# A change to a kernel

A Trainium2 kernel in raw Bass. Each change is traced through the code before it is run; then its result is given, and at the end why.

## The inputs

From the reference program:

~~~python
kernel_name = 'mk_adj_ffn_d2_adj_r2_13e86f'
~~~

The reference program's inputs, by name, type and shape:

~~~text
x: float32 [128, 128, 128]
adj: int32 [128, 128]
L0_gnn_W: float32 [128, 128]
L0_gnn_a: float32 [256, 1]
L0_ffn_gamma: float32 [128]
L0_ffn_beta: float32 [128]
L0_ffn_Wr: float32 [128, 8]
L0_ffn_br: float32 [8]
L0_ffn_W1: float32 [8, 128, 256]
L0_ffn_b1: float32 [8, 256]
L0_ffn_W2: float32 [8, 256, 128]
L0_ffn_b2: float32 [8, 128]
L1_gnn_W: float32 [128, 128]
L1_gnn_a: float32 [256, 1]
L1_ffn_router_w: float32 [32, 128]
L1_ffn_router_b: float32 [32]
L1_ffn_W1: float32 [32, 128, 32]
L1_ffn_b1: float32 [32, 32]
L1_ffn_W2: float32 [32, 32, 128]
L1_ffn_b2: float32 [32, 128]
~~~

## The kernel

This version passes the check below. Parts that the changes do not touch are left out, as marked.

~~~python
from contextlib import ExitStack
import concourse.bass as bass
from concourse import mybir
F32 = mybir.dt.float32
BF16 = mybir.dt.bfloat16
I32 = mybir.dt.int32
U32 = mybir.dt.uint32
ALU = mybir.AluOpType
ACT = mybir.ActivationFunctionType
AX = mybir.AxisListType
P = 128
NGRAPH = 128
G = 4
T = G * P
NG = NGRAPH // G
NTOK = NGRAPH * P
E0, H0 = 8, 256
E1, H1 = 32, 32
EPS = 1e-5
SLOPE = (0.2, 0.01)
MASKED = -(2.0 ** 100)
REGION = NTOK + 2 * P
NB = (E0 * (E0 - 1) // 2, E1)
NTILE = (NTOK // P + NB[0] - 1, NTOK // P + NB[1])
QUADS = NTILE[1] // 4
DUMMY = (NB[0] // 2 * REGION, NB[1] // 2 * REGION)
ROW = 132
WLO, WHI, RS, ID = 128, 129, 130, 131
NOWHERE = 1 << 20
EW = H0 + 2
PW = 2 * EW
VW = H1 + 1 + P
XW = P + 1
TWOS = [(t, 2) for t in range(0, NTILE[0] - 1, 2)] + [(t, 1) for t in range(NTILE[0] // 2 * 2, NTILE[0])]
OF_TILE = [(j, t - a) for j, (a, k) in enumerate(TWOS) for t in range(a, a + k)]
NX, NS, ND = 7, 10, 4
BATCH = ([(0, 2), (2, 2)] + [(4 * b, 4) for b in range(1, NG // 4 - 1)] + [(NG - 4, 2), (NG - 2, 2)],
         [(2 * b, 2) for b in range(NG // 2)])
ORDER = [(l * NG + g, k) for l in range(2) for g, k in BATCH[l]]
OF_GROUP = {g + d: b for b, (g, k) in enumerate(ORDER) for d in range(k)}
LAST = {g + k - 1: b for b, (g, k) in enumerate(ORDER)}
def parts(b):
    g, k = ORDER[b]
    i = g % NG + k - 1 + 6
    if k < 4:
        return i, i, i, i + 1
    return (i, i + 1, i + 2, i + 3) if i < NG - 1 else (i, i + 1, i + 1, i + 2)
PART = [[{parts(b)[p]: b for b in range(len(ORDER)) if ORDER[b][0] // NG == l} for p in range(4)] for l in range(2)]
RB = 4 * G
LOGITS = (T - G * E0, T - G * E1)
def program(nc, x, adj, W_0, a_0, gamma, beta, Wr, br, W1_0, b1_0, W2_0, b2_0,
            W_1, a_1, rw, rb, W1_1, b1_1, W2_1, b2_1, out):
    with ExitStack() as ctx:
        def sb(name, shape, dt=F32):
            return ctx.enter_context(nc.sbuf_tensor(name, shape, dt))
        sems = {}
        def sem(name):
            if name not in sems:
                sems[name] = ctx.enter_context(nc.semaphore(name))
            return sems[name]
        def after(eng, name, n, per=1, k=None):
            if n >= 0:
                eng.wait_ge(sem(name), per * n + (per if k is None else k))
        bank = [ctx.enter_context(nc.psum_tensor(f"bank{i}", [P, T], F32)) for i in range(8)]
        TP, XP, HB, SM = bank[0], bank[1], bank[4], bank[7]
        SB, AB = bank[2:4], bank[5:7]
        xs0 = nc.dram_tensor("xs0", [DUMMY[0] + P, ROW], F32, kind="Internal").ap()
        xs1 = nc.dram_tensor("xs1", [DUMMY[1] + P, ROW], F32, kind="Internal").ap()
        xs = (xs0, xs1)
        x2d = nc.dram_tensor("x2d", [NTOK, XW], F32, kind="Internal").ap()
        vpd = nc.dram_tensor("vpd", [E1 * P, VW], F32, kind="Internal").ap()
        wpd = nc.dram_tensor("wpd", [NB[0] * P, PW], F32, kind="Internal").ap()
        orow = out.rearrange("g t f -> (g t) f")
        xg = (x.rearrange("(n g) t f -> n t g f", g=G), x2d.rearrange("(n g t) f -> n t g f", g=G, t=P))
        ident = sb("ident", [P, P])
        identb = sb("identb", [P, P], BF16)
        onesb = sb("onesb", [P, P], BF16)
        below = sb("below", [P, P], BF16)
        sel96 = sb("sel96", [96, P], BF16)
        cmat = sb("cmat", [P, P])
        eps = sb("eps", [P, 2, 2 * G])
        neghalf = sb("neghalf", [P, 2 * G])
        mask = [sb(f"mask{l}", [P, P], BF16) for l in range(2)]
        wraw = [sb(f"wraw{l}", [P, P + 2]) for l in range(2)]
        wcat = [sb(f"wcat{l}", [P, P]) for l in range(2)]
        wa1 = [sb(f"wa1_{l}", [P, P]) for l in range(2)]
        wa2 = [sb(f"wa2_{l}", [P, P]) for l in range(2)]
        gcol = sb("gcol", [P, 1])
        gk = sb("gk", [P, 1])
        bcol = sb("bcol", [P, 1])
        b1row = sb("b1row", [E0 * 2, P])
        b1t = sb("b1t", [E0 * 2, P])
        bdiag = sb("bdiag", [P, E0 * 2, E0 * 2])
        wr_sb = sb("wr_sb", [P, E0])
        wrg = sb("wrg", [P, E0])
        wrc = [sb("wrc0", [P, E0]), sb("wrc1", [P, E1])]
        cl = [sb("cl0", [P, E0]), sb("cl1", [P, E1])]
        brrow = sb("brrow", [P, E0])
        rw_row = sb("rw_row", [E1, P])
        rwT = sb("rwT", [P, E1])
        w1c = sb("w1c", [P, E0, EW])
        w2s = sb("w2s", [P, E0 * H0])
        b2s = sb("b2s", [96, E0, H0], BF16)
        vt = sb("vt", [P, E1, VW])
        revi = sb("revi", [P, E1], I32)
        rev = [sb("rev0", [P, E0]), sb("rev1", [P, E1])]
        iotai = sb("iotai", [P, E1 + 1], I32)
        iota = sb("iota", [P, E1 + 1])
        tcoli = sb("tcoli", [P, 2], I32)
        tcol = sb("tcol", [P, 2])
        regi = sb("regi", [P, E1 // 2], I32)
        regf = sb("regf", [P, E1 // 2])
        first = [sb(f"first{l}", [P, NB[l] // 2, 2]) for l in range(2)]
        sgn = sb("sgn", [P, E1 // 2, 2])
        shift = sb("shift", [P, E1 // 2, 2])
        pad = sb("pad", [P, ROW])
        xb = [sb(f"xb{s}", [P, G, XW]) for s in range(NX)]
        xs_ = sb("xs_", [P, G, P])
        xT = sb("xT", [P, T])
        x1T = sb("x1T", [P, T])
        st = {k: sb(f"st{k}", [P, G, 6]) for k in "AC"}
        mv = sb("mv", [P, 2, G, 2])
        ve = sb("ve", [P, 2 * G])
        rstd = [sb(f"rstd{s}", [P, 2 * G]) for s in range(2)]
        hg = [sb(f"hg{s}", [P, T]) for s in range(3)]
        nmax = sb("nmax", [P, G])
        nm = sb("nm", [P, G])
        p1 = sb("p1", [P, G, P])
        p2 = sb("p2", [P, G, P])
        pm = sb("pm", [P, G, P])
        pt = sb("pt", [P, T])
        rsum = sb("rsum", [P, G])
        rinv = [sb(f"rinv{s}", [P, G]) for s in range(3)]
        ee = sb("ee", [P, G, P])
        rl = sb("rl", [P, G, P])
        qq = sb("qq", [P, G, P])
        stag = [sb(f"stag{s}", [P, G, ROW]) for s in range(NS)]
        lgb = sb("lgb", [P, 2 * G * E1])
        lg = sb("lg", [P, 2 * G * E1])
        la = sb("la", [P, 2 * G * E1])
        lk = sb("lk", [P, 2 * G * E1])
        ma = sb("ma", [P, RB])
        mb = sb("mb", [P, RB])
        k1 = sb("k1", [P, RB])
        k2 = sb("k2", [P, RB])
        sd = sb("sd", [P, RB])
        hd = sb("hd", [P, RB])
        th = sb("th", [P, RB])
        ka = sb("ka", [P, RB])
        kb = sb("kb", [P, RB])
        kc = sb("kc", [P, RB])
        pid = sb("pid", [P, RB])
        oh = sb("oh", [P, RB * NB[0]], BF16)
        base = [sb(f"base{s}", [P, E1]) for s in range(2)]
        pos = sb("pos", [P, RB * NB[0]])
        posoh = sb("posoh", [P, RB * NB[0]])
        dst = [sb(f"dst{s}", [P, RB], U32) for s in range(ND)]
        cnt = sb("cnt", [P, E1])
        cnti = sb("cnti", [P, E1], I32)
        ntsh = sb("ntsh", [P, E1], I32)
        cum = [sb(f"cum{s}", [P, 2 * E1]) for s in range(2)]
        ge = sb("ge", [P, 2, E1])
        gc = sb("gc", [P, 2, E1])
        bk = sb("bk", [P, 2])
        start = sb("start", [P, 2])
        off = sb("off", [P, 2])
        ohb = sb("ohb", [P, 2, E1])
        rb_ = sb("rb_", [P, E1])
        rbs = sb("rbs", [P, 2])
        sgs = sb("sgs", [P, 2])
        ta = sb("ta", [P, 2])
        tb = sb("tb", [P, 2])
        tc = sb("tc", [P, 2])
        td = sb("td", [P, 2])
        fillf = sb("fillf", [P, E1])
        filli = [sb(f"filli{l}", [P, E1], I32) for l in range(2)]
        tabf = [sb(f"tabf{l}", [P, 4, 2]) for l in range(2)]
        tab = [sb(f"tab{l}", [8, P], I32) for l in range(2)]
        hqT = [sb(f"hqT{s}", [H1 + 1, T]) for s in range(2)]
        with ExitStack() as early:
            def raw(name, shape, dt=F32):
                return early.enter_context(nc.sbuf_tensor(name, shape, dt))
            adj_i = raw("adj_i", [P, P], I32)
            adj_f = raw("adj_f", [P, P])
            arow = raw("arow", [P, 2, 2, P])
            wprod = raw("wprod", [P, 2, 2, P])
            w1raw = raw("w1raw", [P, E0 * H0])
            w1g = raw("w1g", [P, E0 * H0])
            b2raw = raw("b2raw", [96, E0 * P])
            b2r = raw("b2r", [96, E0 * P])
            b2h = raw("b2h", [96, E0 * P], BF16)
            v1raw = raw("v1raw", [P, E1 * H1])
        NXI, NW, NO = 20, 6, 10
        with ExitStack() as first_mixture:
            def fm(name, shape):
                return first_mixture.enter_context(nc.sbuf_tensor(name, shape, F32))
            xi = [fm(f"xi{s}", [P, ROW]) for s in range(NXI)]
            wt = [fm(f"wt{s}", [P, PW]) for s in range(NW)]
            xn = [fm(f"xn{s}", [P, P]) for s in range(2)]
            xnT = [fm(f"xnT{s}", [P, P]) for s in range(2)]
            hT = [fm(f"hT{s}", [P, 4, P]) for s in range(2)]
            ya = [fm(f"ya{s}", [P, P]) for s in range(2)]
            ob = fm("ob", [P, NO, XW])
            st2 = [fm(f"st2_{s}", [P, 6]) for s in range(2)]
            mv2 = [fm(f"mv2_{s}", [P, 2, 2]) for s in range(2)]
            ve2 = fm("ve2", [P, 2])
        TX = [bank[0][:, 0:P], bank[1][:, 0:P]]
        HID = [bank[2][:, :].rearrange("p (j s) -> p j s", j=4), bank[3][:, :].rearrange("p (j s) -> p j s", j=4)]
        YB = [bank[4][:, 0:2 * P], bank[5][:, 0:2 * P]]
        NXQ, NOQ, NVQ = 8, 4, 5
        xq = [sb(f"xq{s}", [P, G, ROW]) for s in range(NXQ)]
        xnq = sb("xnq", [P, G, P])
        xnqT = sb("xnqT", [P, T])
        vq = [sb(f"vq{s}", [P, G, VW]) for s in range(NVQ)]
        oq = [sb(f"oq{s}", [P, G, P]) for s in range(NOQ)]
        TQ, HQ, YQ = bank[0], bank[1:3], bank[3:5]
        def numbers(engine, ap, top):
            return nc.values_load_multi_w_load_instructions(
                ap, engines=[engine], min_val=0, max_val=top,
                skip_runtime_bounds_check_because="the table is made from counts of rows")[1]
        def column(engine, l, k, t, top):
            n = min(8, NTILE[l] - t)
            return numbers(engine, tab[l][2 * k + t // P:2 * k + t // P + 1, t % P:t % P + n], top)
        def rows_out(t):
            j = OF_TILE[t][0]
            return sem(f"x2_out{j % 4}"), 16 * sum(TWOS[a][1] for a in range(j % 4, j + 1, 4))
        def g4(t):
            return t[:, :].rearrange("p (g f) -> p g f", g=G)
        block = ctx.enter_context(nc.Block())
        @block.sync
        def _(sp):
            def const(name, dst_, src):
                sp.dma_start(dst_, src).then_inc(sem(name), 16)
            def load(n):
                l, g = divmod(n, NG)
                after(sp, "x1", n - NX)
                sp.dma_start(xb[n % NX][:, :, 0:(P, XW)[l]], xg[l][g]).then_inc(sem(f"x_in{n % NX}"), 16)
            def fills(l, half):
                sp.wait_ge(sem("fill_row"), l + 1)
                for r in numbers(mybir.EngineType.SP, filli[l][0:1, 16 * half:min(16 * half + 16, NB[l])], DUMMY[l] - P):
                    sp.dma_start(xs[l][bass.ds(r, P), :], pad[:, :]).then_inc(sem(f"filled{l}"), 16)
            def scattered(l):
                for s in range(NS):
                    uses = sum(1 for n in range((l + 1) * NG) if n % NS == s)
                    sp.wait_ge(sem(f"scattered{s}"), 16 * G * uses)
                sp.wait_ge(sem(f"filled{l}"), 16 * (NB[l] + 1))
# ... lines 247 to 322 left out
        def _(pool):
# ... lines 324 to 367 left out
            def scatter(n, half):
                l, g = divmod(n, NG)
                s, b = n % NS, OF_GROUP[n]
                after(pool, "dst", b)
                after(pool, "ids", n)
                for q in (2 * half, 2 * half + 1):
                    c = (n - ORDER[b][0]) * G + q
                    pool.indirect_dma_start(out=xs[l], out_offset=bass.IndirectOffsetOnAxis(ap=dst[b % ND][:, c:c + 1], axis=0),
                                            in_=stag[s][:, q, :], in_offset=None).then_inc(sem(f"scattered{s}"), 16)
            def graph_layer(l):
                leave = {}
                step = 0
                for g, k in BATCH[l]:
                    for d in range(k):
                        step = max(step + 1, parts(OF_GROUP[l * NG + g])[3])
# ... lines 383 to 410 left out
        def _(dve):
            links = [0]
            def link(op):
                op.then_inc(sem("link"), 1)
                links[0] += 1
                dve.wait_ge(sem("link"), links[0])
            def stats(k, n, src):
                l, g = divmod(n, NG)
                if k == "A":
                    after(dve, "var_eps", n - 1)
                elif n:
                    after(dve, "var_eps", n + 4)
                for q in range(G):
                    last = dve.bn_stats(st[k][:, q, :], src[:, q, 0:P])
                link(last)
                for q in range(G):
                    last = dve.bn_aggr(mv[:, "AC".index(k), q, :], st[k][:, q, :])
                last.then_inc(sem(f"moments{k}"), 1)
# ... lines 429 to 480 left out
            def second_bias(part):
                v = b2s[:, :, 0:P]
                def e8(t, lo, hi):
                    return t[lo:hi, :].rearrange("p (e d) -> p e d", e=E0)
                if part == 0:
                    dve.wait_ge(sem("b2_in"), 16)
                    link(dve.tensor_scalar(b2r[:, :], b2raw[:, :], -1.0, None, ALU.add))
                    link(dve.tensor_copy(b2h[:, :], b2r[:, :]))
                elif part == 1:
                    dve.tensor_copy(v[0:32, :, :], e8(b2h, 0, 32))
                    link(dve.tensor_tensor(b2raw[:, :], b2r[:, :], b2h[:, :], ALU.subtract))
                elif part == 2:
                    link(dve.tensor_copy(b2h[:, :], b2raw[:, :]))
                    dve.tensor_copy(v[32:64, :, :], e8(b2h, 32, 64))
                else:
                    link(dve.tensor_tensor(b2r[:, :], b2raw[:, :], b2h[:, :], ALU.subtract))
                    dve.tensor_copy(v[64:96, :, :], e8(b2r, 64, 96)).then_inc(sem("b2s"), 1)
            def expert_weights(part):
                if part == 0:
                    dve.wait_ge(sem("w1_in"), 16 * 2)
                    link(dve.memset(bdiag[:, :, :], 0.0))
                    for k in range(E0 * 2):
                        last = dve.tensor_copy(bdiag[:, k, k:k + 1], bcol[:, 0:1])
                    last.then_inc(sem("bdiag"), 1)
                    dve.tensor_scalar(w1g[:, :], w1raw[:, :], gk[:, 0:1], None, ALU.mult).then_inc(sem("w1g"), 1)
                elif part == 1:
                    dve.wait_ge(sem("b1_ps"), 1)
                    dve.tensor_tensor(b1t[:, :], AB[1][0:E0 * 2, 0:P], b1row[:, :], ALU.add).then_inc(sem("b1t"), 1)
                else:
                    dve.wait_ge(sem("b1_ps"), 2)
                    dve.tensor_copy(w1c[:, :, H0:EW], AB[1][:, P:P + E0 * 2].rearrange("p (e c) -> p e c", e=E0)).then_inc(sem("w1c"), 1)
            def weights(n):
                after(dve, "exps", n)
                after(dve, "pt_ps", n - 1)
                after(dve, "er", n - 3)
                for q in range(G):
                    last = dve.scalar_tensor_tensor(pm[:, q, :], p1[:, q, :], 0.0, p2[:, q, :], ALU.max, ALU.max,
                                                    accum_out=rsum[:, q:q + 1])
                last.then_inc(sem("pm"), 1)
                after(dve, "pm", n)
                dve.reciprocal(rinv[n % 3][:, :], rsum[:, :]).then_inc(sem("rinv"), 1)
            def residual(n):
                l = n // NG
                after(dve, "er", n)
                if n >= NS:
                    dve.wait_ge(sem(f"scattered{n % NS}"), 16 * G * (n // NS))
                to = stag[n % NS][:, :, 0:P]
                if l == 0:
                    link(dve.scalar_tensor_tensor(qq[:, :, :], ee[:, :, :], 1.0, xb[n % NX][:, :, 0:P], ALU.min, ALU.add))
                    dve.tensor_tensor(to, qq[:, :, :], rl[:, :, :], ALU.add).then_inc(sem("x1"), 1)
                else:
                    dve.tensor_tensor(to, xb[n % NX][:, :, 0:P], rl[:, :, :], ALU.add).then_inc(sem("x1"), 1)
            def scores(n):
                l = n // NG
                after(dve, "s_ps", n)
                after(dve, "exps", n - 1)
                link(dve.reduce_max(nmax[:, :], g4(SB[n % 2]), AX.X, negate=True))
                dve.scalar_tensor_tensor(nm[:, :], nmax[:, :], SLOPE[l], nmax[:, :], ALU.mult, ALU.min).then_inc(sem("nm"), 1)
            def ge3(t, k, E):
                return t[:, 0:k * G * E].rearrange("p (g e) -> p g e", e=E)
            def logits(n):
                E = (E0, E1)[n // NG]
                g, k = ORDER[OF_GROUP[n]]
                after(dve, "lg_ps", n)
                after(dve, "rstdC", n)
                o = (n - g) * G
                dve.tensor_tensor(ge3(lgb, k, E)[:, o:o + G, :], SM[:, LOGITS[n // NG]:LOGITS[n // NG] + G * E].rearrange("p (g e) -> p g e", g=G),
                                  stag[n % NS][:, :, RS:RS + 1].broadcast_to([P, G, E]), ALU.mult).then_inc(sem("lg"), 1)
            def wide(c, k, E):
                return c[:, 0:k * G].unsqueeze(2).broadcast_to([P, k * G, E])
            def rows(t, k, E):
                return t[:, 0:E].unsqueeze(1).broadcast_to([P, k * G, E])
            def best(src, k, E, r, m, key):
                a, c = ge3(la, k, E), ge3(lk, k, E)
                link(dve.reduce_max(m[:, 0:k * G], src, AX.X))
                link(dve.tensor_tensor(a, src, wide(m, k, E), ALU.is_ge))
                link(dve.tensor_tensor(c, a, rows(r, k, E), ALU.mult))
                link(dve.reduce_max(key[:, 0:k * G], c, AX.X))
            def first0(b, k):
                E = E0
                L = ge3(lg, k, E)
                link(dve.tensor_tensor(L, ge3(lgb, k, E), rows(cl[0], k, E), ALU.add))
                best(L, k, E, rev[0], ma, k1)
            def second0(b, k):
                E = E0
                L = ge3(lg, k, E)
                link(dve.tensor_tensor(ge3(la, k, E), rows(rev[0], k, E), wide(k1, k, E), ALU.is_equal))
                link(dve.scalar_tensor_tensor(L, ge3(la, k, E), -1e38, L, ALU.mult, ALU.add))
                best(L, k, E, rev[0], mb, k2)
            def pair0(b, k):
                w = k * G
                dve.tensor_tensor(ka[:, 0:w], k1[:, 0:w], k2[:, 0:w], ALU.max)
                dve.tensor_tensor(kb[:, 0:w], k1[:, 0:w], k2[:, 0:w], ALU.min)
                dve.tensor_tensor(sd[:, 0:w], k1[:, 0:w], k2[:, 0:w], ALU.is_gt)
                after(dve, "th", b - 1)
                link(dve.tensor_tensor(hd[:, 0:w], ma[:, 0:w], mb[:, 0:w], ALU.subtract))
                dve.scalar_tensor_tensor(hd[:, 0:w], sd[:, 0:w], 0.5, hd[:, 0:w], ALU.subtract, ALU.mult).then_inc(sem("hd"), 1)
                link(dve.tensor_scalar(kc[:, 0:w], ka[:, 0:w], -0.5, 1.5, ALU.mult, ALU.add))
                link(dve.tensor_tensor(kc[:, 0:w], kc[:, 0:w], ka[:, 0:w], ALU.mult))
                link(dve.scalar_tensor_tensor(pid[:, 0:w], kc[:, 0:w], NB[0] - 1.0, kb[:, 0:w], ALU.add, ALU.subtract))
                after(dve, "rank_ps", b - 1)
                dve.tensor_tensor(ge3(oh, k, NB[0]), rows(iota, k, NB[0]), wide(pid, k, NB[0]), ALU.is_equal).then_inc(sem("oh"), 1)
            def route1(b, k):
                E = E1
                link(dve.tensor_tensor(ge3(lg, k, E), ge3(lgb, k, E), rows(cl[1], k, E), ALU.add))
                best(ge3(lg, k, E), k, E, rev[1], ma, k1)
                after(dve, "rank_ps", b - 1)
                dve.tensor_tensor(ge3(oh, k, E), rows(rev[1], k, E), wide(k1, k, E), ALU.is_equal).then_inc(sem("oh"), 1)
            def places(b):
                g, k = ORDER[b]
                l, w = g // NG, k * G
                B = NB[l]
                after(dve, "rank_ps", b)
                r = SM[:, 0:(w + 1) * B].rearrange("p (g e) -> p g e", e=B)
                old, new = base[b % 2], base[(b + 1) % 2]
                dve.tensor_tensor(new[:, 0:B], old[:, 0:B], r[:, w, :], ALU.add).then_inc(sem("base"), 1)
                dve.tensor_tensor(ge3(pos, k, B), r[:, 0:w, :], old[:, 0:B].unsqueeze(1).broadcast_to([P, w, B]),
                                  ALU.add).then_inc(sem("ranks_read"), 1)
                if l == 0:
                    after(dve, "th", b)
                    for h in range(k):
                        s = (g + h) % NS
                        t = th[:, h * G:(h + 1) * G]
                        dve.tensor_scalar(stag[s][:, :, WLO], t, 0.5, 0.5, ALU.mult, ALU.add)
                        dve.tensor_scalar(stag[s][:, :, WHI], t, -0.5, 0.5, ALU.mult, ALU.add)
                after(dve, "ranks_read", b)
                link(dve.tensor_tensor(ge3(posoh, k, B), ge3(pos, k, B), ge3(oh, k, B), ALU.mult))
                if b >= ND:
                    for m in range(ORDER[b - ND][0], sum(ORDER[b - ND])):
                        dve.wait_ge(sem(f"scattered{m % NS}"), 16 * G * (m // NS + 1))
                with nc.allow_low_precision(reason="row numbers are whole and below 2**24"):
                    dve.reduce_sum(dst[b % ND][:, 0:w], ge3(posoh, k, B), AX.X,
                                   apply_absolute_value=True).then_inc(sem("dst"), 1)
                after(dve, "base", b)
            def tile_table(l):
                B = NB[l]
                end = base[len(BATCH[0]) % 2 if l == 0 else len(ORDER) % 2][:, 0:B]
                f = first[l][:, :, :].rearrange("p a b -> p (a b)")
                s = sgn[:, :, :].rearrange("p a b -> p (a b)")[:, 0:B]
                sh = shift[:, :, :].rearrange("p a b -> p (a b)")[:, 0:B]
                link(dve.tensor_tensor(fillf[:, 0:B], end, s, ALU.mult))
                dve.tensor_tensor(filli[l][:, 0:B], fillf[:, 0:B], sh, ALU.add).then_inc(sem("fill_row"), 1)
                link(dve.tensor_tensor(cnt[:, 0:B], end, f, ALU.subtract))
                link(dve.tensor_scalar(cnti[:, 0:B], cnt[:, 0:B], P - 1.0, None, ALU.add))
                for c in range(2):
                    dve.memset(cum[c][:, 0:E1], 0.0)
                link(dve.tensor_scalar(ntsh[:, 0:B], cnti[:, 0:B], 7, None, ALU.logical_shift_right))
                link(dve.tensor_copy(cum[0][:, E1:E1 + B], ntsh[:, 0:B]))
                for k in range(5):
                    a, d = cum[k % 2], cum[(k + 1) % 2]
                    link(dve.tensor_tensor(d[:, E1:E1 + B], a[:, E1:E1 + B], a[:, E1 - 2 ** k:E1 - 2 ** k + B], ALU.add))
                c = cum[1][:, E1:E1 + B].unsqueeze(1).broadcast_to([P, 2, B])
                link(dve.tensor_tensor(ge[:, :, 0:B], tcol[:, :].unsqueeze(2).broadcast_to([P, 2, B]), c, ALU.is_ge))
                link(dve.tensor_tensor(gc[:, :, 0:B], ge[:, :, 0:B], c, ALU.mult))
                dve.reduce_sum(bk[:, :], ge[:, :, 0:B], AX.X)
                link(dve.reduce_max(start[:, :], gc[:, :, 0:B], AX.X))
                link(dve.tensor_tensor(rb_[:, 0:B], f, s, ALU.mult))
                link(dve.tensor_tensor(rb_[:, 0:B], rb_[:, 0:B], sh, ALU.add))
                dve.tensor_tensor(off[:, :], tcol[:, :], start[:, :], ALU.subtract)
                link(dve.tensor_tensor(ohb[:, :, 0:B], iota[:, 0:B].unsqueeze(1).broadcast_to([P, 2, B]),
                                       bk[:, :].unsqueeze(2).broadcast_to([P, 2, B]), ALU.is_equal))
                dve.tensor_tensor(ge[:, :, 0:B], ohb[:, :, 0:B], rb_[:, 0:B].unsqueeze(1).broadcast_to([P, 2, B]), ALU.mult)
                link(dve.tensor_tensor(gc[:, :, 0:B], ohb[:, :, 0:B], s.unsqueeze(1).broadcast_to([P, 2, B]), ALU.mult))
                dve.reduce_sum(rbs[:, :], ge[:, :, 0:B], AX.X)
                link(dve.reduce_sum(sgs[:, :], gc[:, :, 0:B], AX.X))
                link(dve.tensor_tensor(ta[:, :], off[:, :], sgs[:, :], ALU.mult))
                link(dve.scalar_tensor_tensor(tb[:, :], ta[:, :], float(P), rbs[:, :], ALU.mult, ALU.add))
                link(dve.tensor_scalar(ta[:, :], bk[:, :], float(B), float(DUMMY[l]), ALU.is_equal, ALU.mult))
                dve.tensor_tensor(tabf[l][:, 0, :], ta[:, :], tb[:, :], ALU.add)
                link(dve.tensor_scalar(bk[:, :], bk[:, :], B - 1.0, None, ALU.min))
                last = dve.tensor_scalar(tabf[l][:, 1, :], bk[:, :], float(P), None, ALU.mult)
                if l == 0:
                    link(dve.tensor_scalar(ta[:, :], bk[:, :], 7.0, None, ALU.is_ge))
                    for thr in (13.0, 18.0, 22.0, 25.0, 27.0):
                        link(dve.scalar_tensor_tensor(ta[:, :], bk[:, :], thr, ta[:, :], ALU.is_ge, ALU.add))
                    dve.tensor_scalar(tabf[0][:, 2, :], ta[:, :], float(H0), None, ALU.mult)
                    link(dve.tensor_scalar(tb[:, :], ta[:, :], -0.5, 7.5, ALU.mult, ALU.add))
                    link(dve.tensor_tensor(tb[:, :], tb[:, :], ta[:, :], ALU.mult))
                    link(dve.tensor_tensor(tc[:, :], bk[:, :], tb[:, :], ALU.subtract))
                    link(dve.scalar_tensor_tensor(td[:, :], tc[:, :], 1.0, ta[:, :], ALU.add, ALU.add))
                    last = dve.tensor_scalar(tabf[0][:, 3, :], td[:, :], float(H0), None, ALU.mult)
                last.then_inc(sem("tabf"), 1)
                n = 8 if l == 0 else 4
                dve.wait_ge(sem("tab_ps"), l + 1)
                dve.tensor_copy(tab[l][0:n, :], SM[0:n, 0:P]).then_inc(sem("table"), 1)
            def graph_layer(l):
                at = 0 if l == 0 else len(BATCH[0])
                for i in range(NG + 8):
                    n = l * NG + i
                    if l == 0 and 0 < i < NG:
                        dve.wait_ge(sem(f"x_in{n % NX}"), 16 * (n // NX + 1))
                        stats("A", n, xb[n % NX])
                    if l == 0 and 1 <= i <= 4:
                        if i <= 3:
                            routing_weights(i - 1)
                            expert_weights(i - 1)
                        if i == 1:
                            tables()
                    if i == 1:
                        dve.tensor_copy(base[at % 2][:, 0:NB[l]],
                                        first[l][:, :, :].rearrange("p a b -> p (a b)")).then_inc(sem("base0"), 1)
                        after(dve, "base0", l)
                    if l == 0 and 1 <= i <= 4:
                        second_bias(i - 1)
                    if i in PART[l][3]:
                        places(PART[l][3][i])
                    if 0 <= i - 6 < NG:
                        logits(n - 6)
                        if n - 6 in LAST:
                            after(dve, "lg", n - 6)
                    if l == 0:
                        for p, part in enumerate((first0, second0, pair0)):
                            if i in PART[0][p]:
                                b = PART[0][p][i]
                                part(b, ORDER[b][1])
                    elif i in PART[1][0]:
                        b = PART[1][0][i]
                        route1(b, ORDER[b][1])
                    if 0 <= i - 2 < NG:
                        weights(n - 2)
                    if 0 <= i - 1 < NG:
                        scores(n - 1)
                    if 0 <= i - 4 < NG:
                        residual(n - 4)
                        after(dve, "x1", n - 4)
                        stats("C", n - 4, stag[(n - 4) % NS])
                tile_table(l)
            graph_layer(0)
            def scaled(t):
                dve.wait_ge(sem(f"xi_in{t % NXI}"), 16 * (t // NXI + 1))
                after(dve, "xn_ps", t - 2)
                dve.tensor_scalar(xn[t % 2][:, :], xi[t % NXI][:, 0:P], xi[t % NXI][:, RS:RS + 1], None,
                                  ALU.mult).then_inc(sem("xn"), 1)
            scaled(0)
            for i in range(NTILE[0] + 5):
                if i + 1 < NTILE[0]:
                    scaled(i + 1)
                if i < NTILE[0]:
                    t = i
                    after(dve, "xn_ps", t)
                    after(dve, "l1", t - 2)
                    dve.tensor_copy(xnT[t % 2][:, :], TX[t % 2]).then_inc(sem("xnT"), 1)
                if i >= 5:
                    t = i - 5
                    after(dve, "l2_read", t)
                    after(dve, "ob", t - 2)
                    dve.bn_stats(st2[t % 2][:, :], ob[:, t % NO, 0:P]).then_inc(sem("st2"), 1)
                if 0 <= i - 4 < NTILE[0]:
                    t = i - 4
                    s = t % NXI
                    after(dve, "l2", t)
                    if t >= NO:
                        dve.wait_ge(*rows_out(t - NO))
                    link(dve.scalar_tensor_tensor(ya[t % 2][:, :], YB[t % 2][:, 0:P], xi[s][:, WLO:WLO + 1], xi[s][:, 0:P],
                                                  ALU.mult, ALU.add))
                    dve.scalar_tensor_tensor(ob[:, t % NO, 0:P], YB[t % 2][:, P:2 * P], xi[s][:, WHI:WHI + 1], ya[t % 2][:, :],
                                             ALU.mult, ALU.add).then_inc(sem("l2_read"), 1)
                if i >= 5:
                    t = i - 5
                    j, q = OF_TILE[t]
                    if q == 0:
                        after(dve, "x2_ve", j - 2)
                    after(dve, "st2", t)
                    dve.bn_aggr(mv2[j % 2][:, q, :], st2[t % 2][:, :]).then_inc(sem("ob"), 1)
            graph_layer(1)
            for i in range(QUADS + 2):
                j = i
                if j < QUADS:
                    dve.wait_ge(sem(f"xq_in{j % NXQ}"), 16 * 4 * (j // NXQ + 1))
                    after(dve, "xq_ps", j - 1)
                    dve.tensor_tensor(xnq[:, :, :], xq[j % NXQ][:, :, 0:P],
                                      xq[j % NXQ][:, :, RS:RS + 1].broadcast_to([P, G, P]), ALU.mult).then_inc(sem("xnq"), 1)
                j = i - 2
                if j >= 0:
                    after(dve, "yq", j)
                    if j >= NOQ:
                        dve.wait_ge(sem(f"stored{j % NOQ}"), 16 * 4 * (j // NOQ))
                    dve.scalar_tensor_tensor(oq[j % NOQ][:, :, :], YQ[j % 2][:, :].rearrange("p (g f) -> p g f", g=G), 0.0, xq[j % NXQ][:, :, 0:P], ALU.max,
                                             ALU.add).then_inc(sem("oq"), 1)
        @block.scalar
        def _(act):
            act.wait_ge(sem("ident"), 1)
            act.activation(identb[:, :], ident[:, :], ACT.Copy).then_inc(sem("identb"), 1)
            def spare(k):
                after(act, "spare_ps", k)
                if k < 4:
                    act.activation(w1c[:, 2 * k:2 * k + 2, 0:H0], HB[:, :].rearrange("p (e h) -> p e h", e=2),
                                   ACT.Copy).then_inc(sem("spare"), 1)
                else:
                    act.wait_ge(sem("v2_in"), 16 * 3)
                    act.activation(vt[:, (k - 4) * 16:(k - 3) * 16, 0:H1], HB[:, :].rearrange("p (e h) -> p e h", e=16),
                                   ACT.Copy).then_inc(sem("spare"), 1)
            def graph_layer(l):
                for i in range(NG + 8):
                    n = l * NG + i
                    if l == 0 and 3 <= i < 9:
                        spare(i - 3)
                    if 0 <= i - 1 < NG:
                        after(act, "tx_ps", n - 1)
                        after(act, "s_ps", n - 2)
                        act.activation(xT[:, :], TP[:, :], ACT.Copy).then_inc(sem("xT"), 1)
                    if l == 0 and i - 1 in PART[0][2]:
                        b = PART[0][2][i - 1]
                        after(act, "hd", b)
                        act.activation(th[:, 0:ORDER[b][1] * G], hd[:, 0:ORDER[b][1] * G], ACT.Tanh).then_inc(sem("th"), 1)
                    if 0 <= i - 2 < NG:
                        m = n - 2
                        after(act, "nm", m)
                        after(act, "pm", m - 1)
                        S = g4(SB[m % 2])
                        for q in range(G):
                            act.activation(p1[:, q, :], S[:, q, :], ACT.Exp, bias=nm[:, q:q + 1])
                            last = act.activation(p2[:, q, :], S[:, q, :], ACT.Exp, bias=nm[:, q:q + 1], scale=SLOPE[l])
                        last.then_inc(sem("exps"), 1)
                    if 0 <= i - 4 < NG:
                        m = n - 4
                        after(act, "att_ps", m)
                        after(act, "rinv", m)
                        after(act, "x1", m - 1)
                        for q in range(G):
                            z = AB[m % 2][:, q * P:(q + 1) * P]
                            if l == 0:
                                act.activation(ee[:, q, :], z, ACT.Exp, scale=rinv[m % 3][:, q:q + 1])
                            last = act.activation(rl[:, q, :], z, ACT.Relu, scale=rinv[m % 3][:, q:q + 1])
                        last.then_inc(sem("er"), 1)
                    if 0 <= i - 5 < NG:
                        after(act, "x1_ps", n - 5)
                        after(act, "lg_ps", n - 6)
                        act.activation(x1T[:, :], XP[:, :], ACT.Copy).then_inc(sem("x1T"), 1)
                    if i < NG:
                        act.wait_ge(sem(f"x_in{n % NX}"), 16 * (n // NX + 1))
                        if l == 0:
                            after(act, "rstd", n)
                        after(act, "tx_ps", n - 1)
                        for q in range(G):
                            inverse = rstd[n % 2][:, q:q + 1] if l == 0 else xb[n % NX][:, q, P:XW]
                            last = act.activation(xs_[:, q, :], xb[n % NX][:, q, 0:P], ACT.Copy, scale=inverse)
                        last.then_inc(sem("xn_g"), 1)
                    if 0 <= i - 1 < NG:
                        m = n - 1
                        after(act, "h_ps", m)
                        after(act, "att_ps", m - 3)
                        act.activation(hg[m % 3][:, :], HB[:, :], ACT.Copy).then_inc(sem("hg"), 1)
                    if 0 <= i - 2 < NG:
                        after(act, "pt_ps", n - 2)
                        after(act, "att_ps", n - 3)
                        act.activation(pt[:, :], XP[:, :], ACT.Copy).then_inc(sem("pt"), 1)
            def fills(l):
                act.wait_ge(sem("fill_row"), l + 1)
                for r in numbers(mybir.EngineType.Activation, filli[l][0:1, 16:NB[l]], DUMMY[l] - P):
                    act.dma_start(xs[l][bass.ds(r, P), :], pad[:, :]).then_inc(sem(f"filled{l}"), 16)
            graph_layer(0)
            fills(0)
            for t in range(NTILE[0]):
                after(act, "l1", t)
                after(act, "l2", t - 2)
                for j in range(4):
                    c = (j // 2) * EW + H0 + j % 2
                    last = act.activation(hT[t % 2][:, j, :], HID[t % 2][:, j, :], ACT.Gelu, bias=wt[t % NW][:, c:c + 1])
                last.then_inc(sem("gelu"), 1)
            graph_layer(1)
            fills(1)
            for i in range(QUADS + 1):
                j = i
                if j < QUADS:
                    after(act, "xq_ps", j)
                    after(act, "hq_ps", j - 1)
                    act.activation(xnqT[:, :], TQ[:, :], ACT.Copy).then_inc(sem("xnqT"), 1)
                j = i - 1
                if j >= 0:
                    after(act, "hq_ps", j)
                    after(act, "yq", j - 2)
                    for q in range(4):
                        c = slice(q * P, (q + 1) * P)
                        last = act.activation(hqT[j % 2][0:H1, c], HQ[j % 2][0:H1, c], ACT.Relu, bias=vq[j % NVQ][0:H1, q, H1:H1 + 1])
                    last.then_inc(sem("hqT"), 1)
        @block.tensor
        def _(pe):
            pe.wait_ge(sem("wraw"), 1)
            for l in range(2):
                last = pe.matmul(SM[:, l * (P + 2):(l + 1) * (P + 2)], cmat[:, :], wraw[l][:, :], start=(l == 0), stop=(l == 1),
                                 skip_group_check=True)
            last.then_inc(sem("wcat_ps"), 1)
            pe.wait_ge(sem("identb"), 1)
            def routing_weights(part):
                if part == 0:
                    pe.wait_ge(sem("route_in"), 16 * 6)
                    pe.transpose(SM[:, 0:E1], rw_row[:, :], ident[0:E1, 0:E1]).then_inc(sem("rwT_ps"), 1)
                    return
                pe.wait_ge(sem("gk"), 1)
                pe.wait_ge(sem("rwT"), 1)
                pe.matmul(SM[:, 0:E0], cmat[:, :], wrg[:, :], start=True, stop=False, skip_group_check=True)
                pe.matmul(SM[:, E0:E0 + E1], cmat[:, :], rwT[:, :], start=False, stop=False, skip_group_check=True)
                pe.matmul(SM[:, E0 + E1:E0 + E1 + E0], bcol[:, 0:1].broadcast_to([P, P]), wr_sb[:, :], start=False, stop=True,
                          skip_group_check=True).then_inc(sem("wrc_ps"), 1)
            def first_bias(part):
                if part == 0:
                    pe.wait_ge(sem("w1_in"), 16 * 2)
                    pe.wait_ge(sem("bdiag"), 1)
                    for k in range(E0 * 2):
                        last = pe.matmul(AB[1][0:E0 * 2, 0:P], bdiag[:, k, :], w1raw[:, k * P:(k + 1) * P], start=(k == 0),
                                         stop=(k == E0 * 2 - 1))
                    last.then_inc(sem("b1_ps"), 1)
                else:
                    pe.wait_ge(sem("b1t"), 1)
                    pe.transpose(AB[1][:, P:P + E0 * 2], b1t[:, :], ident[0:E0 * 2, 0:E0 * 2]).then_inc(sem("b1_ps"), 1)
            def spare(k):
                if k < 4:
                    pe.wait_ge(sem("w1g"), 1)
                    pe.matmul(HB[:, :], cmat[:, :], w1g[:, k * T:(k + 1) * T], start=True, stop=True).then_inc(sem("spare_ps"), 1)
                else:
                    pe.wait_ge(sem("v_in"), 16)
                    pe.matmul(HB[:, :], cmat[:, :], v1raw[:, (k - 4) * T:(k - 3) * T], start=True,
                              stop=True).then_inc(sem("spare_ps"), 1)
            def turn(to, src, done):
                for q in range(G):
                    last = pe.transpose(to[:, q * P:(q + 1) * P], src[:, q, 0:P], ident[:, :])
                last.then_inc(sem(done), 1)
            def graph_layer(l):
                E = (E0, E1)[l]
                B = NB[l]
                for i in range(NG + 8):
                    n = l * NG + i
                    if 0 <= i - 1 < NG:
# ... lines 905 to 918 left out
                        S = SB[m % 2]
# ... lines 920 to 949 left out
                    if 0 <= i - 5 < NG:
                        m = n - 5
                        after(pe, "x1T", m)
                        after(pe, "lg", m - 1)
                        after(pe, "ranks_read", max([b for r, b in PART[l][2].items() if r < i], default=l * len(BATCH[0]) - 1))
                        if m == 0:
                            pe.wait_ge(sem("wrc"), 1)
# ... lines 957 to 1044 left out
_INS = ["x", "adj", "L0_gnn_W", "L0_gnn_a", "L0_ffn_gamma", "L0_ffn_beta", "L0_ffn_Wr", "L0_ffn_br", "L0_ffn_W1",
        "L0_ffn_b1", "L0_ffn_W2", "L0_ffn_b2", "L1_gnn_W", "L1_gnn_a", "L1_ffn_router_w", "L1_ffn_router_b",
        "L1_ffn_W1", "L1_ffn_b1", "L1_ffn_W2", "L1_ffn_b2"]
def kernel(**inputs):
# ... lines 1049 to 1053 left out
    for name in _INS:
        a = np.ascontiguousarray(inputs[name])
        arrays[f"in_{name}"] = a
        args.append(nc.dram_tensor(f"in_{name}", a.shape, mybir.dt.from_np(a.dtype), kind="ExternalInput").ap())
    o = nc.dram_tensor("out", [NGRAPH, P, P], F32, kind="ExternalOutput").ap()
# ... lines 1059 to 1062 left out
~~~

## The check

Each version is built for the chip and then run in the instruction-level simulator with its race detector on. The run must end, and the outputs must be finite and agree with the reference within bounds. A version can fail by a data race, a semaphore race, a deadlock, NaN or inf, wrong values, a read of memory that it has not written, or a refusal by the build. The simulator fills memory that was never written with NaN and refuses most reads of bytes that still belong to an earlier tile.

## Change 1, to the kernel above

~~~diff
--- before.py
+++ after.py
@@ -34,7 +34,7 @@
 TWOS = [(t, 2) for t in range(0, NTILE[0] - 1, 2)] + [(t, 1) for t in range(NTILE[0] // 2 * 2, NTILE[0])]
 OF_TILE = [(j, t - a) for j, (a, k) in enumerate(TWOS) for t in range(a, a + k)]
 NX, NS, ND = 7, 10, 4
-BATCH = ([(0, 2), (2, 2)] + [(4 * b, 4) for b in range(1, NG // 4 - 1)] + [(NG - 4, 2), (NG - 2, 2)],
+BATCH = ([(2 * b, 2) for b in range(4)] + [(4 * b, 4) for b in range(2, NG // 4 - 2)] + [(2 * b, 2) for b in range(NG // 2 - 4, NG // 2)],
          [(2 * b, 2) for b in range(NG // 2)])
 ORDER = [(l * NG + g, k) for l in range(2) for g, k in BATCH[l]]
 OF_GROUP = {g + d: b for b, (g, k) in enumerate(ORDER) for d in range(k)}
@@ -682,6 +682,8 @@
                         after(dve, "base0", l)
                     if l == 0 and 1 <= i <= 4:
                         second_bias(i - 1)
+                    if 0 <= i - 2 < NG:
+                        weights(n - 2)
                     if i in PART[l][3]:
                         places(PART[l][3][i])
                     if 0 <= i - 6 < NG:
@@ -696,8 +698,6 @@
                     elif i in PART[1][0]:
                         b = PART[1][0][i]
                         route1(b, ORDER[b][1])
-                    if 0 <= i - 2 < NG:
-                        weights(n - 2)
                     if 0 <= i - 1 < NG:
                         scores(n - 1)
                     if 0 <= i - 4 < NG:
~~~

### Trace

1. The hunks in order.
 - Hunk 1: `BATCH[0]` gets a new split of the 32 groups. This alters `ORDER`, `OF_GROUP`, `LAST`, `PART`, the `dst` slot cycle, and the parity used to pick `base`.
 - Hunk 2: `weights(n - 2)` is added on the vector queue ahead of `places`. It touches `pm`, `rsum`, `rinv` and the waits `exps`, `pt_ps`, `er`.
 - Hunk 3: the old `weights(n - 2)` after the routing parts is removed.

2. New list, with NG = 32. The pairs start at 0, 2, 4, 6 (b = 0..3). The fours start at 8, 12, 16, 20 (b = 4..7). The pairs start at 24, 26, 28, 30 (b = 8..11). Every group is covered once, and the length goes from 10 to 12. The parity stays even, and `base[at % 2]` and `base[len(BATCH[0]) % 2 ...]` still agree.

3. Does a four-group batch still fit in `SM`? `r = SM[:, 0:(w + 1) * B]` with w = 16, B = 28 takes 476 columns, and `LOGITS[0]` is 512 - 32 = 480. The two ranges stay apart, and `dst` with RB = 16 is wide enough.

4. `parts(b)` by hand, `i = g % NG + k - 1 + 6`:
 - b = 0: i = 7, giving (7, 7, 7, 8). b = 3: i = 13, giving (13, 13, 13, 14).
 - b = 4: i = 8 + 3 + 6 = 17, giving (17, 18, 19, 20). b = 5: (21, 22, 23, 24). b = 6: (25, 26, 27, 28).
 - b = 7: i = 29, below NG - 1 = 31, giving (29, 30, 31, 32).
 - b = 8: k = 2, i = 24 + 1 + 6 = 31, giving (31, 31, 31, 32).
 - b = 9: (33, 33, 33, 34). b = 11: (37, 37, 37, 38), inside the 40 trips.

5. Do b = 7 and b = 8 share a key? `PART` is built as `{parts(b)[p]: b for b in range(len(ORDER)) ...}`. For p = 2 both have key 31, and for p = 3 both have key 32. A dictionary keeps the later value, so `PART[0][2][31] = 8` and `PART[0][3][32] = 8`; batch 7 has vanished from both. The old list had (29, 30, 31, 32) for g = 20, then (33, 34, 34, 35) for g = 24 and (35, 35, 35, 36) for g = 28, with no shared key within one part.

6. Consequence on the vector queue. `first0(7)` runs at i = 29 and `second0(7)` at i = 30. At i = 31 `first0(8)`, `second0(8)` and `pair0(8)` run. `pair0(7)` is never emitted.
 `pair0(8)` holds `after(dve, "th", b - 1)`, which is a wait for `th` >= 8. The first seven calls, b = 0..6, have raised `hd` to 7.

7. Who raises `th`? Only the scalar queue: `if l == 0 and i - 1 in PART[0][2]`, then `after(act, "hd", b)`, then `Tanh` with `.then_inc(sem("th"), 1)`. For b = 0..6 this gives `th` = 7. The next entry is b = 8 at i = 32, and it waits for `hd` >= 9.
 `hd` is 7 and its next increment sits behind the `th` >= 8 wait in `pair0(8)`. Vector waits for the eighth `th`, and scalar waits for the ninth `hd`. Neither can move, on any schedule.

8. Can the moved `weights` stop the kernel earlier? At trip i it waits for `exps` n - 2. The scalar queue reaches that after `xT` n - 1 and the `th` of trip i - 1, whose `hd` came from vector trip i - 1. `nm` n - 2 came from `scores` in trip i - 1. The tensor queue's printed wait on `ranks_read` covers r < i and so needs `places` of trip i, but it stands in the i - 5 block, behind the i - 1 block. The lines raising `tx_ps` are left out. No earlier cycle is visible.

9. Does the move race on its buffers? `pm`, `rsum` and `rinv` are not touched by `places`, `logits` or the routing parts, and its own waits travel with it. `rinv` is rewritten behind `er` n - 5, the reader three groups back, so that order is kept.

10. Could an earlier slot wait block? `places(4)` at i = 20 waits for batch 0's scatters, which need `dst` from `places(0)` at i = 8. The `ids` lines and the pool's `leave` are left out (graph_layer), yet the printed `step = max(step + 1, ...)` schedules later steps rather than dropping batches. Residual at n = 10 needs group 0's scatter, also long available.

11. Weighing: the move in hunks 2 and 3 shows no fault. The key collision in hunk 1 drops batch 7's `pair0` and `places`, and the first effect is the `th`/`hd` cycle around trip 31 of layer 0, certain on every schedule. Wrong destinations for groups 20..23 would come later and are never reached. The forecast is a hang.

Verdict before the run: it deadlocks (chance of passing: 2 in 100).

### Result

The version deadlocked.

~~~text
DeadlockException: Deadlock detected!
simulate(): machine quiescent with 29 timeline(s) still parked — deadlock:
  core 0 I-10351: parked on SemWait { wait: SyncWait { sync_type: semaphore, id: 230, ant_name: Some("th"), wait_mode: sem_ge_imm, wait_value: Some(8), wait_reg: None }, receive_overhead_ns: 7 }
  core 0 I-16155: parked on SemWait { wait: SyncWait { sync_type: semaphore, id: 225, ant_name: Some("hd"), wait_mode: sem_ge_imm, wait_value: Some(9), wait_reg: None }, receive_overhead_ns: 8 }
  core 0 I-20353: parked on SemWait { wait: SyncWait { sync_type: semaphore, id: 226, ant_name: Some("oh"), wait_mode: sem_ge_imm, wait_value: Some(9), wait_reg: None }, receive_overhead_ns: 29 }
[cut]
~~~

## Trying a fix

Step 5 found the fault: `parts(7)` and `parts(8)` share keys 31 and 32, so `pair0(7)` is lost. The parked waits, `th` for 8 and `hd` for 9, are step 7's cycle. Batch 7 needs its own trips; compressing it in `parts` keeps the new split.

~~~diff
--- before.py
+++ after.py
@@ -45,5 +45,5 @@
     if k < 4:
         return i, i, i, i + 1
-    return (i, i + 1, i + 2, i + 3) if i < NG - 1 else (i, i + 1, i + 1, i + 2)
+    return (i, i + 1, i + 2, i + 3) if i < NG - 3 else (i, i + 1, i + 1, i + 2)
 PART = [[{parts(b)[p]: b for b in range(len(ORDER)) if ORDER[b][0] // NG == l} for p in range(4)] for l in range(2)]
 RB = 4 * G
~~~

Batch 7 has i = 29 and becomes (29, 30, 30, 31), while batch 8 stays (31, 31, 31, 32), so all twelve batches keep every part. `places(7)` precedes `first0(8)` in trip 31, as the original's last batch of four preceded its following pair at trip 35. Batches 4 to 6 keep their trips. The remaining risk is the tensor and pool code left out, with the earlier rank matmul, and a fault of the moved `weights` that the hang hid. Chance of passing: 88 in 100.

The patched version passed the check.

The pass confirms that twelve batches with distinct keys run through, with `weights` ahead of `places`; nothing was run on a chip, and no run tested the move alone. The patch cures the fault: `pair0(7)` and `places(7)` are emitted again, at trips 30 and 31. It keeps the new split and the move, and gives up batch 7's spread, since `second0(7)` and `pair0(7)` now share trip 30.

## Why change 1 failed

`PART` is a dictionary comprehension keyed by `parts(b)[p]`, so two batches with one key in a part leave only the later one. A spread batch of four that starts at group g has keys g + 11 and g + 12 in parts 2 and 3, and a pair at g + 4 has the same two. Before the change the last four, at group 24, had i = 33 and took the compressed form, which protected it. The waits are in the program itself, so a chip would hang too: the hang page of the Trainium skill names unsatisfiable semaphore waits as a cause.

The trace in hindsight. The forecast was right. Step 5 decided it, and steps 6 and 7 turned the shared keys into the waits of the message. Step 10 leaned on the partly left-out pool code, and step 8 on the left-out `tx_ps` lines. The result bears out step 8's view that the moved `weights` stops nothing before trip 31. The move also stands in the patched version, which passed, so in the simulator it does no harm beside that batch schedule. The wrong destinations for groups 20 to 23 named in step 11 were never reached.

To carry over. When a change regroups batches whose trip numbers are dictionary keys, compute the keys of all batches, first where the batch size or the form of the keys changes, and check that none repeats within a part. A silent overwrite drops a producer whose semaphore counts later batches still expect.
